# Relation-pass one-hots moved from the Vector to the Scalar engine, link preparation unrolled from that loop, and soft-pass one-hots read their iota from PSUM

A Trainium2 kernel in raw Bass, reviewed for correctness before it was run.

## The reference

~~~python
import numpy as np
import jax
import jax.numpy as jnp
def _softmax(x, axis=-1):
    return jax.nn.softmax(x, axis=axis)
def _gelu(x):
    return jax.nn.gelu(x, approximate=True)
def _silu(x):
    return jax.nn.silu(x)
def _sigmoid(x):
    return jax.nn.sigmoid(x)
def _layernorm(x, axis=-1, eps=1e-05):
    m = jnp.mean(x, axis=axis, keepdims=True)
    v = jnp.var(x, axis=axis, keepdims=True)
    return (x - m) / jnp.sqrt(v + eps)
def _scatter_add(tgt, idx, src, axis=0):
    return tgt.at[idx].add(src)
def _segment_sum(src, seg, n):
    return jax.ops.segment_sum(src, seg, n)
kernel_name = 'mk_gnn_preln_d4_gnn_r32_447097'
def setup_inputs(seed: int=0):
    np.random.seed(seed)
    _w = jnp.asarray
    def _rec_inputs():
        import jax
        import jax.numpy as jnp
        _gk = jax.random.key(seed)
        x = -0.000202 + 1 * jax.random.normal(jax.random.fold_in(_gk, 1), (3125, 128), jnp.float32)
        src = jax.random.randint(jax.random.fold_in(_gk, 2), (100000,), 0, 3125, jnp.int32)
        dst = jnp.minimum((3125 * jax.random.uniform(jax.random.fold_in(_gk, 3), (100000,)) ** 2.0).astype(jnp.int32), 99999)
        _o = jnp.argsort(dst, stable=True)
        src = src[_o]
        dst = dst[_o]
        edge_attr_32 = 0.000196303 + 1.00016 * jax.random.normal(jax.random.fold_in(_gk, 12), (100000, 32), jnp.float32)
        edge_type_8 = jax.random.randint(jax.random.fold_in(_gk, 14), (100000,), 0, 8, jnp.int32)
        edge_weight = jax.random.uniform(jax.random.fold_in(_gk, 15), (100000,), jnp.float32, 0.0, 0.999999)
        return (x, src, dst, edge_attr_32, edge_type_8, edge_weight)
    x, src, dst, edge_attr_32, edge_type_8, edge_weight = _rec_inputs()
    def _L0_gnn_setup():
        import jax, jax.numpy as jnp
        import numpy as np
        N, F, H, E = (50000, 128, 128, 25000)
        BN_EPS = 1e-05
        key = jax.random.key(seed)
        k1, k2, k3, k4, k5, k6 = jax.random.split(key, 6)
        return {'feature': jax.random.normal(k1, (N, F), dtype=jnp.float32), 'weight': jax.random.normal(k2, (F, H), dtype=jnp.float32) * (1.0 / np.sqrt(H)), 'bias': jax.random.normal(k3, (H,), dtype=jnp.float32) * (1.0 / np.sqrt(H)), 'bn_gamma': jnp.ones((H,), dtype=jnp.float32), 'bn_beta': jnp.zeros((H,), dtype=jnp.float32), 'edge_weight': jax.random.uniform(k4, (E,), dtype=jnp.float32), 'edge_row': jax.random.randint(k5, (E,), 0, N, dtype=jnp.int32), 'edge_col': jax.random.randint(k6, (E,), 0, N, dtype=jnp.int32)}
    _L0_gnn_all = _L0_gnn_setup()
    _L0_gnn_in = {k: v for k, v in _L0_gnn_all.items() if k in ('weight', 'bias', 'bn_gamma', 'bn_beta')}
    del _L0_gnn_all
    def _L1_gnn_setup():
        import jax, jax.numpy as jnp
        import numpy as np
        N_NODES = 50000
        N_EDGES = 25000
        IN_FEAT = 128
        OUT_FEAT = 128
        NUM_REL = 8
        key = jax.random.key(seed)
        k_h, k_w, k_s, k_d, k_r = jax.random.split(key, 5)
        h = jax.random.normal(k_h, (N_NODES, IN_FEAT), dtype=jnp.float32)
        gain = float(np.sqrt(2.0))
        bound = gain * float(np.sqrt(6.0 / (IN_FEAT + OUT_FEAT)))
        weight = jax.random.uniform(k_w, (NUM_REL, IN_FEAT, OUT_FEAT), dtype=jnp.float32, minval=-bound, maxval=bound)
        src = jax.random.randint(k_s, (N_EDGES,), 0, N_NODES, dtype=jnp.int64)
        dst = jax.random.randint(k_d, (N_EDGES,), 0, N_NODES, dtype=jnp.int64)
        rel = jax.random.randint(k_r, (N_EDGES,), 0, NUM_REL, dtype=jnp.int64)
        return {'h': h, 'weight': weight, 'src': src, 'dst': dst, 'rel': rel}
    _L1_gnn_all = _L1_gnn_setup()
    _L1_gnn_in = {k: v for k, v in _L1_gnn_all.items() if k in ('weight',)}
    del _L1_gnn_all
    def _L2_gnn_setup():
        import jax, jax.numpy as jnp
        import numpy as np
        N_NODES = 50000
        N_EDGES = 18750
        CHANNELS = 128
        HEADS = 8
        key = jax.random.key(seed)
        k1, k2, k3 = jax.random.split(key, 3)
        x = jax.random.normal(k1, (N_NODES, CHANNELS), dtype=jnp.float32)
        edge_index = jax.random.randint(k2, (2, N_EDGES), 0, N_NODES, dtype=jnp.int32)
        att = jax.random.normal(k3, (HEADS, 2 * (CHANNELS // HEADS)), dtype=jnp.float32)
        return {'x': x, 'edge_index': edge_index, 'att': att}
    _L2_gnn_all = _L2_gnn_setup()
    _L2_gnn_in = {k: v for k, v in _L2_gnn_all.items() if k in ('att',)}
    del _L2_gnn_all
    def _L3_gnn_setup():
        import jax, jax.numpy as jnp
        import numpy as np
        N_NODES = 50000
        N_EDGES = 25000
        IN_F = 128
        OUT_F = 128
        HEADS = 8
        HEAD_DIM = OUT_F // HEADS
        EDGE_F = 32
        key = jax.random.key(seed)
        ks = jax.random.split(key, 14)
        s = lambda fan_in: 1.0 / np.sqrt(fan_in)
        return {'node_features': jax.random.normal(ks[0], (N_NODES, IN_F), jnp.float32), 'edge_index': jax.random.randint(ks[1], (2, N_EDGES), 0, N_NODES, jnp.int64), 'edge_features': jax.random.normal(ks[2], (N_EDGES, EDGE_F), jnp.float32), 'Wq': jax.random.uniform(ks[3], (IN_F, OUT_F), jnp.float32, -s(IN_F), s(IN_F)), 'bq': jnp.zeros((OUT_F,), jnp.float32), 'Wk': jax.random.uniform(ks[4], (IN_F, OUT_F), jnp.float32, -s(IN_F), s(IN_F)), 'bk': jnp.zeros((OUT_F,), jnp.float32), 'Wv': jax.random.uniform(ks[5], (IN_F, OUT_F), jnp.float32, -s(IN_F), s(IN_F)), 'bv': jnp.zeros((OUT_F,), jnp.float32), 'We': jax.random.uniform(ks[6], (EDGE_F, HEADS), jnp.float32, -s(EDGE_F), s(EDGE_F)), 'be': jnp.zeros((HEADS,), jnp.float32), 'Wo': jax.random.uniform(ks[7], (OUT_F, OUT_F), jnp.float32, -s(OUT_F), s(OUT_F)), 'bo': jnp.zeros((OUT_F,), jnp.float32)}
    _L3_gnn_all = _L3_gnn_setup()
    _L3_gnn_in = {k: v for k, v in _L3_gnn_all.items() if k in ('Wq', 'bq', 'Wk', 'bk', 'Wv', 'bv', 'We', 'be', 'Wo', 'bo')}
    del _L3_gnn_all
    return {'x': x, 'src': src, 'dst': dst, 'edge_attr_32': edge_attr_32, 'edge_type_8': edge_type_8, 'edge_weight': edge_weight, 'L0_gnn_weight': _L0_gnn_in['weight'], 'L0_gnn_bias': _L0_gnn_in['bias'], 'L0_gnn_bn_gamma': _L0_gnn_in['bn_gamma'], 'L0_gnn_bn_beta': _L0_gnn_in['bn_beta'], 'L1_gnn_weight': _L1_gnn_in['weight'], 'L2_gnn_att': _L2_gnn_in['att'], 'L3_gnn_Wq': _L3_gnn_in['Wq'], 'L3_gnn_bq': _L3_gnn_in['bq'], 'L3_gnn_Wk': _L3_gnn_in['Wk'], 'L3_gnn_bk': _L3_gnn_in['bk'], 'L3_gnn_Wv': _L3_gnn_in['Wv'], 'L3_gnn_bv': _L3_gnn_in['bv'], 'L3_gnn_We': _L3_gnn_in['We'], 'L3_gnn_be': _L3_gnn_in['be'], 'L3_gnn_Wo': _L3_gnn_in['Wo'], 'L3_gnn_bo': _L3_gnn_in['bo']}
def reference(x, src, dst, edge_attr_32, edge_type_8, edge_weight, L0_gnn_weight, L0_gnn_bias, L0_gnn_bn_gamma, L0_gnn_bn_beta, L1_gnn_weight, L2_gnn_att, L3_gnn_Wq, L3_gnn_bq, L3_gnn_Wk, L3_gnn_bk, L3_gnn_Wv, L3_gnn_bv, L3_gnn_We, L3_gnn_be, L3_gnn_Wo, L3_gnn_bo):
    import jax
    import jax.numpy as jnp
    def _L0_gnn_ref(feature, weight, bias, bn_gamma, bn_beta, edge_weight, edge_row, edge_col):
        import jax, jax.numpy as jnp
        import numpy as np
        N, F, H, E = (50000, 128, 128, 25000)
        BN_EPS = 1e-05
        xw = feature @ weight
        msgs = edge_weight[:, None] * xw[edge_col]
        agg = jax.ops.segment_sum(msgs, edge_row, num_segments=feature.shape[0])
        new_feature = agg + bias
        mean = jnp.mean(new_feature, axis=0)
        var = jnp.var(new_feature, axis=0)
        new_feature = (new_feature - mean) * jax.lax.rsqrt(var + BN_EPS) * bn_gamma + bn_beta
        new_feature = jax.nn.relu(new_feature)
        return feature + new_feature
    def _L1_gnn_ref(h, weight, src, dst, rel):
        import jax, jax.numpy as jnp
        import numpy as np
        N_NODES = 50000
        N_EDGES = 25000
        IN_FEAT = 128
        OUT_FEAT = 128
        NUM_REL = 8
        n_nodes = h.shape[0]
        hw = jnp.einsum('ni,rio->nro', h, weight)
        msg = hw[src, rel]
        out = jax.ops.segment_sum(msg, dst, num_segments=n_nodes)
        return out
    def _L2_gnn_ref(x, edge_index, att):
        import jax, jax.numpy as jnp
        import numpy as np
        N_NODES = 50000
        N_EDGES = 18750
        CHANNELS = 128
        HEADS = 8
        src, dst = (edge_index[0], edge_index[1])
        n = x.shape[0]
        h = att.shape[0]
        d = att.shape[1] // 2
        x_src = x[src].reshape(-1, h, d)
        x_dst = x[dst].reshape(-1, h, d)
        a_src, a_dst = (att[:, :d], att[:, d:])
        alpha = jnp.einsum('ehd,hd->eh', x_src, a_src) + jnp.einsum('ehd,hd->eh', x_dst, a_dst)
        alpha = jnp.where(alpha >= 0, alpha, 0.2 * alpha)
        seg_max = jax.ops.segment_max(alpha, dst, num_segments=n)
        seg_max = jnp.maximum(seg_max, 0.0)
        alpha = jnp.exp(alpha - seg_max[dst])
        seg_sum = jax.ops.segment_sum(alpha, dst, num_segments=n)
        alpha = alpha / jnp.maximum(seg_sum[dst], 1e-10)
        weighted = x_src * alpha[..., None]
        out = jax.ops.segment_sum(weighted, dst, num_segments=n)
        return out.reshape(n, -1)
    def _L3_gnn_ref(node_features, edge_index, edge_features, Wq, bq, Wk, bk, Wv, bv, We, be, Wo, bo):
        import jax, jax.numpy as jnp
        import numpy as np
        N_NODES = 50000
        N_EDGES = 25000
        IN_F = 128
        OUT_F = 128
        HEADS = 8
        HEAD_DIM = OUT_F // HEADS
        EDGE_F = 32
        n_nodes = node_features.shape[0]
        n_edges = edge_index.shape[1]
        sources, targets = (edge_index[0], edge_index[1])
        scale = HEAD_DIM ** (-0.5)
        Q = (node_features @ Wq + bq).reshape(n_nodes, HEADS, HEAD_DIM)
        K = (node_features @ Wk + bk).reshape(n_nodes, HEADS, HEAD_DIM)
        V = (node_features @ Wv + bv).reshape(n_nodes, HEADS, HEAD_DIM)
        Q_t = Q[targets]
        K_s = K[sources]
        V_s = V[sources]
        scores = jnp.sum(Q_t * K_s, axis=-1) * scale
        scores = scores + (edge_features @ We + be)
        max_s = jax.ops.segment_max(scores, targets, num_segments=n_nodes)
        scores = scores - max_s[targets]
        exp_s = jnp.exp(scores)
        denom = jax.ops.segment_sum(exp_s, targets, num_segments=n_nodes) + 1e-10
        probs = exp_s / denom[targets]
        weighted_V = probs[:, :, None] * V_s
        aggregated = jax.ops.segment_sum(weighted_V.reshape(n_edges, -1), targets, num_segments=n_nodes)
        return aggregated @ Wo + bo
    edge_index = jnp.stack([src, dst])
    h = jnp.maximum(_layernorm(x, axis=-1), 0.0)
    x = x + _L0_gnn_ref(h, L0_gnn_weight, L0_gnn_bias, L0_gnn_bn_gamma, L0_gnn_bn_beta, edge_weight, src, dst)
    h = jnp.maximum(_layernorm(x, axis=-1), 0.0)
    x = x + _L1_gnn_ref(h, L1_gnn_weight, src, dst, edge_type_8)
    h = jnp.maximum(_layernorm(x, axis=-1), 0.0)
    x = x + _L2_gnn_ref(h, edge_index, L2_gnn_att)
    h = jnp.maximum(_layernorm(x, axis=-1), 0.0)
    x = x + _L3_gnn_ref(h, edge_index, edge_attr_32, L3_gnn_Wq, L3_gnn_bq, L3_gnn_Wk, L3_gnn_bk, L3_gnn_Wv, L3_gnn_bv, L3_gnn_We, L3_gnn_be, L3_gnn_Wo, L3_gnn_bo)
    return x
_drawn_inputs = setup_inputs
def setup_inputs(seed=0):
    import zlib
    import numpy as np
    out = dict(_drawn_inputs(seed))
    spreads = {'L0_gnn_bn_gamma': (1.0, 0.2),
     'L0_gnn_bn_beta': (0.0, 0.1),
     'L3_gnn_bq': (0.0, 0.8),
     'L3_gnn_bk': (0.0, 0.8),
     'L3_gnn_bv': (0.0, 0.8),
     'L3_gnn_be': (0.0, 0.8),
     'L3_gnn_bo': (0.0, 0.8)}
    factors = {'edge_attr_32': 8.0,
     'L0_gnn_bias': 8.0,
     'L3_gnn_Wq': 8.0,
     'L3_gnn_Wk': 8.0,
     'L3_gnn_Wv': 3.835,
     'L3_gnn_We': 8.0,
     'L3_gnn_Wo': 3.94}
    for name, (base, spread) in spreads.items():
        noise = np.random.default_rng([zlib.crc32(name.encode()), seed]).standard_normal(out[name].shape)
        drawn = base * np.exp(spread * noise) if base else spread * noise
        out[name] = jnp.asarray(drawn.astype(out[name].dtype))
    for name, factor in factors.items():
        out[name] = (out[name] * factor).astype(out[name].dtype)
    return out
~~~

## The kernel before

This version passed the check below.

Parts that the change does not touch are left out, as marked.

~~~python
import concourse.bass as bass
from concourse import mybir
from contextlib import ExitStack
F32 = mybir.dt.float32
BF16 = mybir.dt.bfloat16
I32 = mybir.dt.int32
ALU = mybir.AluOpType
ACT = mybir.ActivationFunctionType
AXX = mybir.AxisListType.X
ENG = mybir.EngineType
P = 128
N = 3125
F = 128
E = 100000
EF = 32
NREL = 8
HEADS = 8
HD = F // HEADS
NB = -(-N // P)
NBX = NB + 1
NLAST = N - (NB - 1) * P
NLAST16 = 48
EP = 125
EP16 = 112
EC = E // EP
REC = 16
D_, S_, T_, W_, POS_, EE_ = 0, 1, 2, 3, 4, 8
NKEY = 64
PADKEY = NKEY * NKEY - 1
BODY = 16
QUAD = 4
HALF = 8
T = -(-(E // P + 1 + NB) // BODY) * BODY
BODIES = T // BODY
FL = P + 1
CE = BODIES * FL
BIG = 1e30
LN_EPS = 1e-5
ATT = 16
ATT_BUFS = 5
ATT_STEPS = 2 * ATT_BUFS
ATT_ROUNDS = EC // ATT // ATT_STEPS
GROUPS = P * EC // P
MG_T = E // P
TC = -(-T // P)
MSG = F + 1
PLACES = P * T
NQ = T // QUAD
NH = T // HALF
T_FULL = -(-(E // P + 1 + NB - 1) // HALF) * HALF
NQ_FULL = T_FULL // QUAD
NH_FULL = T_FULL // HALF
RING = 6
SPAN = RING * HALF
QUADS = SPAN // QUAD
DEEP = 4
HOTS = 8
TURNED = 5
TURN_AHEAD = 3
ENDS = 6
AHEAD = 3
ROUNDS = T // SPAN
CHUNKS = SPAN // BODY
SETS = -(-BODIES // QUAD)
N_BASES = BODIES * (QUAD + 1)
REL_BUFS = 7
SET_AT = 4
END_AT = SET_AT + 4 * SETS + 4
LATER = REL_BUFS + 1
N_FIRST = 1 + QUAD
N_CONSTS = 5 + 7 + 1 + 2 * HEADS
assert EP * EC == E and EC % (2 * ATT * ATT_BUFS) == 0 and NB % 2 == 1 and T * REC * 4 <= 56 * 1024
assert SPAN * 2 * F + QUAD * F + 2 * QUAD * HEADS <= T * REC and SPAN * (F + 1) + AHEAD * HALF + (TURNED + HOTS) * QUAD * F <= T * REC and ROUNDS * SPAN == T and RING % 2 == RING % AHEAD == 0
assert BODY * HEADS == P and CHUNKS == 3
def gnn(nc, a, out):
    ctx = ExitStack()
    with ctx:
        def sb(name, shape, dt=F32):
            return ctx.enter_context(nc.sbuf_tensor(name, shape, dt))
        def sem(name):
            return ctx.enter_context(nc.semaphore(name))
        def dram(name, shape, dt=F32):
            return nc.dram_tensor(name, shape, dt, kind="Internal").ap()
        rec = dram("rec", [P * EC, REC])
# ... lines 85 to 92 left out
        X = sb("X", [P, NB, F])
# ... lines 94 to 148 left out
        banks = ctx.enter_context(nc.psum_tensor("banks", [P, 8, QUAD * P], F32))
# ... lines 150 to 153 left out
        N_OH = AHEAD * HALF * P
# ... lines 155 to 159 left out
        H = work[:, 0:NB * F].rearrange("p (b f) -> p b f", f=F)
# ... lines 161 to 188 left out
        sc_ring = arena[:, spare + 3 * P:spare + 6 * P].rearrange("p (c w) -> p c w", c=CHUNKS)
        spare += 6 * P
        ends_sel = arena[:, spare:spare + 2 * BODY].rearrange("p (a t) -> p a t", a=2)
        ends_in = arena[0:HEADS, spare + 2 * BODY:spare + 4 * BODY].rearrange("p (a t) -> p a t", a=2)
        carry = arena[0:HEADS, spare + 4 * BODY:spare + 6 * BODY + 1]
        carry_col = arena[:, spare + 6 * BODY + 2:spare + 6 * BODY + 4]
        rescale = arena[0:HEADS, spare + 6 * BODY + 4:spare + 6 * BODY + 7]
        flat_attr = attr[:, :, :, :].rearrange("p a b c -> p (a b c)")
        oht_ring = flat_attr[:, 0:2 * QUAD * P].rearrange("p (r q c) -> p r q c", q=QUAD, c=P)
        carry_exp = flat_attr[0:HEADS, 2 * QUAD * P:2 * QUAD * P + 2 * P].rearrange("p (a k) -> p a k", a=2)
        links = [flat_attr[0:HEADS, 1280 + i * T // 2:1280 + (i + 1) * T // 2].bitcast(BF16) for i in range(3)]
        first_local = flat_attr[0:HEADS, 1280 + 3 * T // 2:1280 + 3 * T // 2 + BODIES]
        turn_bank = psA[:, 0:2, :].rearrange("p a b -> p (a b)")
        link_bank = psA[:, 2:4, :].rearrange("p a b -> p (a b)")
        quad_sums = psA[:, 4:8, 0:F + HEADS]
        quad_bases = maps[:, 0:N_BASES].rearrange("p (c v) -> p c v", v=QUAD + 1)
        scan_in = [onehot[:, 0, 4 * i:4 * i + 4, :] for i in range(2)]
        scan_id = [onehot[:, 1, 4 * i:4 * i + 4, :] for i in range(2)]
        ids_row = [onehot[0:HEADS, 2, :, :].rearrange("p a b -> p (a b)")[:, 0:T],
                   onehot[0:HEADS, 0, :, :].rearrange("p a b -> p (a b)")[:, 0:T]]
        same_row = [onehot[0:HEADS, 1, :, :].rearrange("p a b -> p (a b)")[:, 0:T],
                    flat_acc_0[0:HEADS, T:2 * T]]
        rel_oh = arena[:, N_OH:N_OH + REL_BUFS * QUAD * P].rearrange("p (q j c) -> p q j c", j=QUAD, c=P)
        spare_bank = banks[:, 7, :]
        stage0 = 2 * NB * F
        rel_stage = work[:, stage0:stage0 + 2 * NREL * F].rearrange("p (r w) -> p r w", r=2)
        kv_stage = rel_stage[:, :, 0:2 * F]
        dst_i = scores[:, 0:EC].bitcast(I32)
        src_i = scores[:, EC:2 * EC].bitcast(I32)
        typ_i = scores[:, 2 * EC:3 * EC].bitcast(I32)
        w_in = scores[:, 3 * EC:4 * EC]
# ... lines 220 to 241 left out
        place_t2 = idx_a[:, 0:T]
        def bc(ap, n):
            return ap.rearrange("p (k o) -> p k o", o=1).to_broadcast([ap.shape[0], ap.shape[1], n])
        def rep(ap, n):
            return ap.rearrange("p (o k) -> p o k", o=1).to_broadcast([ap.shape[0], n, ap.shape[1]])
        def blocks_of(engine, row, first, n, top=NB):
            _, regs = nc.values_load_multi_w_load_instructions(
                maps[row:row + 1, bass.ds(first, n)], engines=[engine], min_val=0, max_val=top,
# ... lines 250 to 311 left out
        tile_ends = sem("tile_ends")
        ends_copied = sem("ends_copied")
        tile_ends_rdy = sem("tile_ends_rdy")
        sc_turned = sem("sc_turned")
        ends_rdy = sem("ends_rdy")
        ends_mm = sem("ends_mm")
        carry_rdy = sem("carry_rdy")
        carry_mm = sem("carry_mm")
        diff_rdy = sem("diff_rdy")
        diff_turned = sem("diff_turned")
        rescale_exp = sem("rescale_exp")
        rescale_rdy = sem("rescale_rdy")
        rescale_turned = sem("rescale_turned")
        scaled = sem("scaled")
        src_sub = sem("src_sub")
        centred = sem("centred")
        squared = sem("squared")
        ln_var = sem("ln_var")
        ln_sd = sem("ln_sd")
        h_rdy = sem("h_rdy")
        h_t = sem("h_t")
        h_t_sb = sem("h_t_sb")
        h_mm = sem("h_mm")
        h_out = sem("h_out")
        h_out_act = sem("h_out_act")
        tab_out = [sem(f"tab_out{i}") for i in range(2)]
        msgs_done = sem("msgs_done")
        bn_in = sem("bn_in")
        bn_mm = sem("bn_mm")
        bn_var = sem("bn_var")
        bn_sd = sem("bn_sd")
# ... lines 343 to 394 left out
        def _(sp):
# ... lines 396 to 434 left out
            for h in range(RING, NH_FULL):
                sp.wait_ge(agg, at_agg["0b"] + (h - RING + 1) * HALF)
                load_half(h * HALF, h % RING)
            for b in range(NB):
# ... lines 439 to 456 left out
        def _(pool):
# ... lines 458 to 534 left out
            for q in range(NQ_FULL):
                if q >= QUADS:
                    pool.wait_ge(agg, at_agg["1"] + QUAD * (q + 1) - SPAN)
                for t in range(QUAD * q, QUAD * (q + 1)):
                    nc.gpsimd.indirect_dma_start(
                        row_ring[:, t % SPAN, :], None, rel_table,
                        bass.IndirectOffsetOnAxis(ap=idx_b[:, t:t + 1], axis=0)).then_inc(quad_in[q % QUADS], 16)
            for n, table, ring in ((2, gat_table, gat_ring), (3, kv_table, kv_ring)):
                if n == 2:
# ... lines 544 to 549 left out
                for q in range(NQ_FULL):
                    if q >= QUADS:
                        pool.wait_ge(agg, at_agg[f"{n}"] + QUAD * (q + 1) - SPAN)
                    for t in range(QUAD * q, QUAD * (q + 1)):
                        nc.gpsimd.indirect_dma_start(
                            ring[:, t % SPAN, :], None, table,
                            bass.IndirectOffsetOnAxis(ap=idx_a[:, t:t + 1], axis=0)).then_inc(quad_in[q % QUADS], 16)
        @block.scalar
        def _(act):
            act.dma_start(X[:, 0:NB - 1, :], a["x"][0:(NB - 1) * P, :].rearrange("(b p) f -> p b f", p=P))\
                .then_inc(x_in, 16)
            act.wait_ge(pads_set, 2)
            for rows in (slice(0, NLAST16), slice(NLAST16, NLAST)):
                act.dma_start(X[rows, NB - 1, :], a["x"][(NB - 1) * P:N, :][rows, :]).then_inc(x_in, 16)
            act.dma_start(w0[:], a["L0_gnn_weight"]).then_inc(first_in, 16)
            for i in range(QUAD):
                act.dma_start(we_blk[EF * i:EF * (i + 1), HEADS * i:HEADS * (i + 1)], a["L3_gnn_We"])\
                    .then_inc(first_in, 16)
            def load(dst, src):
                act.dma_start(dst, src).then_inc(consts_in, 16)
            def load_consts():
                load(w_rel[:], a["L1_gnn_weight"].rearrange("r i o -> i r o"))
# ... lines 572 to 578 left out
                for h in range(HEADS):
                    for i in range(2):
                        load(att_col[HD * h:HD * (h + 1), i:i + 1],
                             a["L2_gnn_att"][h, HD * i:HD * (i + 1)].rearrange("(n o) -> n o", o=1))
            def squares(at):
                for i in range(2):
                    act.wait_ge(centred, at + i + 1)
                    nc.scalar.activation(H2[:, nodes_part(i), :], H[:, nodes_part(i), :], ACT.Square)\
                        .then_inc(squared, 1)
            def std(n):
                squares(squares_at[n])
                act.wait_ge(ln_var, n)
                nc.scalar.activation(col[:, 4, :], col[:, 3, :], ACT.Sqrt).then_inc(ln_sd, 1)
            def transpose_out(n, b):
                act.wait_ge(h_t, n * NB + b + 1)
                nc.scalar.activation(hT[:, b % 2, :], psT[:, b % 2, 0, :], ACT.Copy).then_inc(h_t_sb, 1)
            def soft_out(n, ex):
                ph = f"{n}"
                def turn_out(q):
                    act.wait_ge(tr_done, at_turn[ph] + q + 1)
                    nc.scalar.activation(oht_ring[:, q % 2, :, :], psT[:, q % 2, :, :], ACT.Copy).then_inc(oht_rdy, 1)
                def body(i, k, q, linking):
                    done = at_chunk[ph] + i
                    if linking and k == 3:
                        act.wait_ge(diff_turned, done)
                        nc.scalar.activation(ex((i - 1) % CHUNKS),
                                             link_bank[:, 64:64 + P].rearrange("p (t h) -> p t h", h=HEADS),
                                             ACT.Exp, scale=-1.0).then_inc(ex_rdy, 1)
                    if q + 2 < NQ_FULL:
                        turn_out(q + 2)
                    if linking and k == 2:
                        act.wait_ge(diff_rdy, done)
                        nc.scalar.activation(rescale[:, 1:2], rescale[:, 0:1], ACT.Exp, scale=-1.0)\
                            .then_inc(rescale_exp, 1)
# ... lines 613 to 618 left out
            for b in range(NB):
                if b + 1 < NB:
                    transpose_out(0, b + 1)
                act.wait_ge(h_mm, b + 1)
                nc.scalar.activation(nodes[:, b, :], pout(b)[:, 0:F], ACT.Copy).then_inc(h_out, 1)
            act.wait_ge(work_zero, 1)
            def attr_out(g, i):
                act.wait_ge(attr_t, g * ATT_STEPS + (i + 1))
                if not isinstance(g, int) or i >= 2:
                    act.wait_ge(attr_mm, g * ATT_STEPS + (i - 1))
                nc.scalar.activation(onehot_t[:, i % 2, :, 0:EP], psT[:, i % 2, :, 0:EP], ACT.Copy)\
                    .then_inc(attr_t_sb, 1)
            def biases_out(g, i):
                act.wait_ge(attr_mm, g * ATT_STEPS + (i + 1))
                nc.scalar.activation(recs[0:EP, bass.ds(g * (ATT_STEPS * ATT) + i * ATT, ATT), EE_:EE_ + HEADS],
                                     psG[0:EP, i % 2, 0, :].rearrange("p (c h) -> p c h", h=HEADS), ACT.Copy)\
# ... lines 635 to 640 left out
            for q in range(NQ_FULL):
                act.wait_ge(tr_done, q + 1)
                if q >= TURNED:
                    act.wait_ge(got, q - TURNED + 1)
                nc.scalar.activation(onehot_tq[:, q % TURNED, :, :], ps_turn[q % DEEP], ACT.Copy).then_inc(oht_rdy, 1)
            squares(squares_at["bn"])
            act.wait_ge(bn_var, 1)
            nc.scalar.activation(bn[:, 2, :], bn[:, 1, :], ACT.Sqrt).then_inc(bn_sd, 1)
            std(2)
            transpose_out(1, 0)
            for b in range(NB):
                if b + 1 < NB:
                    transpose_out(1, b + 1)
                act.wait_ge(h_mm, NB + b + 1)
                if b >= 2:
                    act.wait_ge(tab_out[b % 2], 16 * (b // 2))
                nc.scalar.activation(rel_stage[:, b % 2, 0:512], pout(b)[:, 0:512], ACT.Copy)\
                    .then_inc(h_out_act, 1)
            for m in range(SETS):
                act.wait_ge(ids_turned, m + 1)
                nc.scalar.activation(scan_id[m % 2], spare_bank.rearrange("p (j c) -> p j c", c=P), ACT.Copy).then_inc(ids_copied, 1)
            std(3)
            for b in range(NB):
                transpose_out(2, b)
            soft_out(2, lambda c: gat_ring[:, BODY * c:BODY * (c + 1), F:F + HEADS])
            std(4)
            for b in range(NB):
                transpose_out(3, b)
            soft_out(3, lambda c: kv_ring[:, BODY * c:BODY * (c + 1), F - HEADS:F])
            for b in range(NB):
                transpose_out(4, b)
        @block.tensor
        def _(pe):
            def node_products(n, weights):
                pe.wait_ge(h_rdy, n + 1)
                nc.tensor.transpose(psT[:, 0, 0, :], H[:, 0, :], ident).then_inc(h_t, 1)
                for b in range(NB):
                    if b + 1 < NB:
                        nc.tensor.transpose(psT[:, (b + 1) % 2, 0, :], H[:, b + 1, :], ident).then_inc(h_t, 1)
                    pe.wait_ge(h_t_sb, n * NB + b + 1)
                    if b >= 2:
# ... lines 682 to 690 left out
            def soft_pass(n, rows, width, sum_rows):
                ph = f"{n}"
                def turn(q):
                    pe.wait_ge(oh_rdy, at_oh[ph] + q + 1)
                    for j in range(QUAD):
                        ins = nc.tensor.transpose(psT[:, q % 2, j, :], span_oh[:, q % QUADS, j, :], ident)
# ... lines 697 to 709 left out
                def sum_quad(q, places):
                    pe.wait_ge(added, at_added[ph] + QUAD * q)
                    zero_sums(True)
                    pe.wait_ge(wgt_rdy, NQ_FULL * (n - 2) + q + 1)
                    for j in range(QUAD):
                        nc.tensor.matmul(quad_sums[:, bass.ds(places[j], 1), :], span_oh[:, q % QUADS, j, :],
                                         sum_rows(QUAD * (q % QUADS) + j), start=False, stop=False)
                    zero_sums(False).then_inc(agg, QUAD)
                held = {"blocks": blocks_of(ENG.PE, 0, 0, BODY)}
                def body(i, k, q, linking):
                    done = at_chunk[ph] + i
                    if linking and k == 0:
                        pe.wait_ge(quad_rdy, at_quad[ph] + min(q, NQ_FULL))
                        pe.wait_ge(diff_rdy, done - 1)
                        nc.tensor.transpose(turn_bank[:, 0:P], sc_ring[:, (i - 1) % CHUNKS, :], ident).then_inc(sc_turned, 1)
                    if q + 2 < NQ_FULL:
                        turn(q + 2)
# ... lines 727 to 747 left out
                    if linking and k == 2:
                        pe.wait_ge(diff_rdy, done)
                        nc.tensor.transpose(link_bank[:, 64:64 + P], seg_a, ident).then_inc(diff_turned, 1)
                    if linking and k == 3:
                        pe.wait_ge(rescale_rdy, done)
# ... lines 753 to 785 left out
            for m in range(2):
                for i in range(2):
                    nc.tensor.matmul(base_ps[0:NBX, 2, 2 * m + i:2 * m + i + 1], cum[:, m, i:i + NBX],
                                     ones[:, 0:1], start=True, stop=True)
            nc.tensor.matmul(base_ps[:, 1, 0:2], ones[:], vio[:, 2:4], start=True, stop=True).then_inc(base_mm, 1)
            pe.wait_ge(map_col, 1)
            nc.tensor.matmul(base_ps[0:NBX, 2, 0:2], lower[0:NBX, 0:NBX], n_tiles[:], start=True, stop=True)\
# ... lines 793 to 834 left out
            def turn(q):
                pe.wait_ge(oh_rdy, q + 1)
                if q >= DEEP:
                    pe.wait_ge(oht_rdy, q - DEEP + 1)
# ... lines 839 to 843 left out
            for q in range(NQ_FULL):
# ... lines 845 to 854 left out
                ins.then_inc(got, 1)
            pe.wait_ge(quad_rdy, NQ_FULL)
            zero_blocks(True)
            for h in range(NH_FULL):
                if h % 2 == 0:
                    blocks = blocks_of(ENG.PE, 32, HALF * h, BODY)
                pe.wait_ge(oh_rdy, at_oh["0b"] + h + 1)
                pe.wait_ge(msg_in[h % RING], 16 * (h // RING + 1))
                for j in range(HALF):
                    ins = nc.tensor.matmul(block_sums[:, bass.ds(blocks[HALF * (h % 2) + j], 1), :],
                                           onehot[:, h % AHEAD, j, :], msg_seq[:, h % RING, j, 0:F],
                                           start=False, stop=False)
                ins.then_inc(agg, HALF)
            zero_blocks(False).then_inc(sums_done, 1)
            for i, src in enumerate((H, H2)):
                if i == 0:
                    pe.wait_ge(bn_in, 1)
                for b in range(NB):
                    if i == 1 and b in (0, nodes_part(1).start):
                        pe.wait_ge(squared, squares_at["bn"] + (1 if b == 0 else 2))
                    k = NLAST if b == NB - 1 else P
                    ins = nc.tensor.matmul(psG[:, 0, 0, :], ones[0:k, :], src[0:k, b, :],
# ... lines 877 to 886 left out
            def spread_ends(i):
                row, half = (0, 0, P - 1, P - 1, 0)[i], slice((i % 2) * (T // 2), (i % 2 + 1) * (T // 2))
                pe.wait_ge(ids_copied, SETS)
                pe.wait_ge(ends_copied, i)
                what = dst_id[:, half] if i < 4 else dst_local[:, 0:T:BODY]
                nc.tensor.matmul(spare_bank[0:HEADS, 0:what.shape[1]], ident[:, row:row + 1].to_broadcast([P, HEADS]), what,
                                 start=True, stop=True).then_inc(tile_ends, 1)
            pe.wait_ge(h_out, 2 * NB)
            pe.wait_ge(h_out_act, NB)
            zero_blocks(True)
            for q in range(NQ_FULL):
                if q % QUAD == 0:
# ... lines 899 to 901 left out
                    if 0 <= q - END_AT < 20:
                        spread_ends((q - END_AT) // 4)
                pe.wait_ge(oh_rdy, at_oh["1"] + q + 1)
                pe.wait_ge(quad_in[q % QUADS], 16 * QUAD * (q // QUADS + 1))
                for j in range(QUAD):
                    ins = nc.tensor.matmul(block_sums[:, bass.ds(blocks[QUAD * (q % QUAD) + j], 1), :],
                                           rel_oh[:, q % REL_BUFS, j, :], row_ring[:, (QUAD * q + j) % SPAN, :],
                                           start=False, stop=False)
                ins.then_inc(agg, QUAD)
            zero_blocks(False).then_inc(sums_done, 1)
            node_products(2, [att_blk[:]])
# ... lines 913 to 917 left out
        def _(dve):
            V = nc.vector
            def drain():
                dve.drain()
            def layernorm(n):
# ... lines 923 to 929 left out
                        .then_inc(centred, 1)
                for i in range(2):
                    dve.wait_ge(squared, squares_at[n] + i + 1)
                    V.tensor_reduce(col[:, 2, nodes_part(i)], H2[:, nodes_part(i), :], AXX, ALU.add)
                drain()
                V.tensor_scalar(col[:, 3, :], col[:, 2, :], 1.0 / F, LN_EPS, ALU.mult, ALU.add).then_inc(ln_var, 1)
                dve.wait_ge(ln_sd, n)
                V.reciprocal(col[:, 5, :], col[:, 4, :])
                drain()
                V.scalar_tensor_tensor(H, H, 0.0, bc(col[:, 5, :], F), ALU.max, ALU.mult).then_inc(h_rdy, 1)
            def block_out(n, b, put):
                dve.wait_ge(h_mm, n * NB + b + 1)
                put(b, pout(b)).then_inc(h_out, 1)
            def soft_pass(n, f0, weights, score):
                ph, d0 = f"{n}", (F if f0 == 0 else 0)
                def hot(q):
                    V.tensor_tensor(span_oh[:, q % QUADS, :, :], rep(iota[:, :], QUAD),
                                    bc(dst_local[:, QUAD * q:QUAD * q + QUAD], P), ALU.is_equal).then_inc(oh_rdy, 1)
                def segments(ch):
                    dve.wait_ge(sc_turned, ch + (at_chunk[ph] + 1))
                    starts = flags[:, ch * FL:(ch + 1) * FL]
                    V.tensor_tensor_scan(seg_a, starts[:, 0:P], turn_bank[:, 0:P], -BIG, ALU.add, ALU.max)
                    drain()
                    V.tensor_tensor_scan(seg_b[:, ::-1], starts[:, 1:FL][:, ::-1], seg_a[:, ::-1], -BIG, ALU.add, ALU.max)
                    drain()
                    V.tensor_tensor(ends_sel, rep(tile_sel[:], 2), bc(seg_b[:, ::P - 1], BODY), ALU.mult)\
                        .then_inc(ends_rdy, 1)
                def carries(ch):
                    dve.wait_ge(ends_mm, ch + (at_chunk[ph] + 1))
                    lk, through, back = (row[:, ch * BODY:(ch + 1) * BODY] for row in links)
                    V.tensor_tensor(ends_in[:, 1, :], link_bank[0:HEADS, BODY:2 * BODY], lk, ALU.add)
                    V.tensor_tensor(ends_in[:, 0, 0:BODY - 1], link_bank[0:HEADS, 1:BODY], lk[:, 0:BODY - 1], ALU.add)
# ... lines 962 to 999 left out
                def scale_first(ch, block):
                    dve.wait_ge(rescale_turned, ch + (at_chunk[ph] + 1))
                    dve.wait_ge(added, ch * BODY + at_added[ph])
                    by = link_bank[:, 192:192 + HEADS]
                    rows = acc[:, bass.ds(block, 1), f0:f0 + F].rearrange("p o (h d) -> p (o h) d", d=HD)
                    V.tensor_tensor(rows, rows, bc(by, HD), ALU.mult).then_inc(scaled, 1)
                    den = acc[:, bass.ds(block, 1), d0:d0 + HEADS]
                    V.tensor_tensor(den, den, by.rearrange("p (o h) -> p o h", o=1), ALU.mult).then_inc(scaled, 1)
                def add_quad(q, base):
                    dve.wait_ge(agg, q * QUAD + (at_agg[ph] + QUAD))
                    dve.wait_ge(added, q * QUAD + at_added[ph])
                    at = acc[:, bass.ds(base, QUAD), :]
                    V.tensor_tensor(at, at, quad_sums, ALU.add).then_inc(added, QUAD)
                held = {}
                def body(i, k, q, linking):
                    if q + 3 < NQ_FULL:
                        if q + 3 >= QUADS:
                            dve.wait_ge(agg, at_agg[ph] + QUAD * (q + 4 - QUADS))
                        hot(q + 3)
                    if 0 <= q - 9 < NQ_FULL:
                        if k == 1:
                            held["bases"] = blocks_of(ENG.DVE, 96, (i - 2) * (QUAD + 1), QUAD, NBX - QUAD)
                            if i > 2:
                                dve.wait_ge(scaled, at_scaled[ph] + 2 * (i - 2))
                        add_quad(q - 9, held["bases"][(k - 1) % 4])
                    if k == 0 and i > 2:
                        scale_first(i - 2, blocks_of(ENG.DVE, 96, (i - 3) * (QUAD + 1) + QUAD, 1)[0])
                    if 0 <= q - 8 < NQ_FULL:
                        dve.wait_ge(ex_rdy, at_chunk[ph] + i - 1)
                        rows, ex = weights(QUAD * ((q - 8) % QUADS))
                        rows = rows.rearrange("p s (h d) -> p s h d", d=HD)
                        V.tensor_tensor(rows, rows, ex.rearrange("p s (h o) -> p s h o", o=1)
                                        .to_broadcast([P, QUAD, HEADS, HD]), ALU.mult).then_inc(wgt_rdy, 1)
                    if q < NQ_FULL:
                        dve.wait_ge(got, at_got[ph] + q + 1)
                        dve.wait_ge(quad_in[q % QUADS], 16 * QUAD * (at_in[ph] * quad_turns[q % QUADS] + q // QUADS + 1))
                        score(q, sc_ring[:, i % CHUNKS, QUAD * HEADS * k:QUAD * HEADS * (k + 1)])
                    if linking:
                        pieces[k](i - 1)
                V.memset(carry[:, :], -BIG)
                drain()
                for q in range(3):
                    hot(q)
                steps(body)
                dve.wait_ge(added, at_added[ph] + T_FULL)
            def shares(eps_op, f0):
                den, d0 = H2[:, :, 0:HEADS], (F if f0 == 0 else 0)
                V.tensor_scalar(den, acc[:, 0:NB, d0:d0 + HEADS], 1e-10, None, eps_op)
                drain()
                V.reciprocal(den, den)
                drain()
                V.tensor_tensor(H.rearrange("p b (h d) -> p b h d", d=HD),
                                acc[:, 0:NB, f0:f0 + F].rearrange("p b (h d) -> p b h d", d=HD),
                                den.rearrange("p b (h o) -> p b h o", o=1).to_broadcast([P, NB, HEADS, HD]), ALU.mult)\
                    .then_inc(acc_used, 1)
            V.memset(dst_i, PADKEY)
            V.memset(src_i, PADKEY).then_inc(pads_set, 1)
            V.memset(X[:, NB - 1, :], 0.0)
# ... lines 1058 to 1285 left out
            def hot_deep(q):
                if q >= HOTS:
                    dve.wait_ge(tr_done, q - HOTS + 1)
                V.tensor_tensor(onehot_q[:, q % HOTS, :, :], rep(iota[:, :], QUAD),
                                bc(dst_local[:, QUAD * q:QUAD * q + QUAD], P), ALU.is_equal).then_inc(oh_rdy, 1)
            for q in range(HOTS - 1):
                hot_deep(q)
            for q in range(NQ_FULL):
# ... lines 1294 to 1297 left out
                if q >= QUADS:
                    dve.wait_ge(quad_out[q % QUADS], 16 * QUAD * (q // QUADS))
                V.tensor_tensor(msg_ring[:, k:k + QUAD, 0:F], ps_got[q % DEEP],
                                bc(weight[:, QUAD * q:QUAD * q + QUAD], F), ALU.mult)
# ... lines 1302 to 1305 left out
            def prepare(h):
# ... lines 1307 to 1311 left out
                dve.wait_ge(src_sub, h + 1)
                V.tensor_tensor(onehot[:, b, :, :], rep(iota[:, :], HALF), bc(local, P), ALU.is_equal).then_inc(oh_rdy, 1)
            dve.wait_ge(oh_rdy, at_oh["0b"])
            prepare(0)
            prepare(1)
            prepare(2)
            for h in range(AHEAD, NH_FULL):
                dve.wait_ge(agg, at_agg["0b"] + HALF * (h - AHEAD + 1))
                prepare(h)
            dve.wait_ge(sums_done, 1)
            V.tensor_tensor(H, block_sums[:, 0:NB, :], rep(vecs[:, 0, :], NB), ALU.add).then_inc(bn_in, 1)
            dve.wait_ge(bn_mm, 1)
            V.tensor_scalar(bn[:, 0, :], psG[:, 0, 0, :], 1.0 / N, None, ALU.mult)
# ... lines 1325 to 1349 left out
            def widen(m):
                k = min(QUAD, BODIES - QUAD * m)
                V.tensor_copy(scan_in[m % 2][:, 0:k, :].rearrange("p a (t h) -> p (a t) h", h=HEADS),
                              bc(dst_id[:, QUAD * BODY * m:BODY * (QUAD * m + k)], HEADS)).then_inc(ids_wide, 1)
            def compare_ids(m):
                k = min(QUAD, BODIES - QUAD * m)
                dve.wait_ge(ids_copied, m + 1)
                V.tensor_tensor(fl_c[:, QUAD * m:QUAD * m + k, 1:P], scan_id[m % 2][:, 0:k, 1:P],
                                scan_id[m % 2][:, 0:k, 0:P - 1], ALU.not_equal)
                if m + 2 < SETS:
                    widen(m + 2)
            def set_links():
                drain()
                firsts, lasts = ids_row
                linked, whole = same_row
                V.tensor_tensor(whole, firsts, lasts, ALU.is_equal)
                V.tensor_tensor(linked[:, 0:T - 1], lasts[:, 0:T - 1], firsts[:, 1:T], ALU.is_equal)
                V.memset(linked[:, T - 1:T], 0.0)
                drain()
                V.tensor_tensor(firsts, linked, whole, ALU.mult)
                V.tensor_tensor(lasts[:, 0:T - 1], linked[:, 0:T - 1], whole[:, 1:T], ALU.mult)
                V.memset(lasts[:, T - 1:T], 0.0)
                drain()
                for row, to in ((linked, links[0]), (firsts, links[1]), (lasts, links[2])):
                    V.tensor_scalar(to, row, -1.0, BIG, ALU.add, ALU.mult)
                drain()
                V.memset(vio[:, 0:1], 0.0).then_inc(links_set, 1)
            fl_c = flags[:, 0:CE].rearrange("p (j e) -> p j e", e=FL)
            widen(0)
            widen(1)
            for q in range(NQ_FULL):
                at = q - LATER
                if 0 <= at - SET_AT < 4 * SETS and q % 4 == 0:
                    compare_ids((at - SET_AT) // 4)
                if at == END_AT - 3:
                    V.memset(fl_c[:, :, 0:1], 0.0)
                    V.memset(fl_c[:, :, P:FL], 0.0)
                    V.tensor_reduce(tile_sel[:], ident.rearrange("p (t h) -> p t h", h=HEADS), AXX, ALU.add)
                    V.tensor_reduce(head_sel[:], ident.rearrange("p (t h) -> p h t", h=HEADS), AXX, ALU.add)
                    drain()
                    V.tensor_scalar(flags[:, 0:CE], flags[:, 0:CE], -BIG, None, ALU.mult)
                if 0 <= at - END_AT < 20 and q % 4 == 0:
                    i = (at - END_AT) // 4
                    to = ids_row[i // 2][:, (i % 2) * (T // 2):(i % 2 + 1) * (T // 2)] if i < 4 else first_local
                    dve.wait_ge(tile_ends, i + 1)
                    V.tensor_copy(to, spare_bank[0:HEADS, 0:to.shape[1]]).then_inc(ends_copied, 1)
                if at == END_AT + 20:
                    set_links()
                if at == END_AT + 24:
                    V.tensor_tensor(sc_t, sc_t, rep(be[:], T), ALU.add)
                if q >= REL_BUFS:
                    dve.wait_ge(agg, at_agg["1"] + QUAD * (q - REL_BUFS + 1))
                V.tensor_tensor(rel_oh[:, q % REL_BUFS, :, :], rep(iota[:, :], QUAD),
                                bc(dst_local[:, QUAD * q:QUAD * q + QUAD], P), ALU.is_equal).then_inc(oh_rdy, 1)
            dve.wait_ge(sums_done, 2)
            V.tensor_tensor(X[:, :, :], X[:, :, :], block_sums[:, 0:NB, :], ALU.add)
            drain()
            layernorm(3)
            def gat_out(b, ps):
                V.tensor_copy(H2[:, b, 0:HEADS], ps[:, 0:HEADS])
                return V.tensor_copy(s_dst[:, b, :], ps[:, HEADS:2 * HEADS])
            for b in range(NB):
                block_out(2, b, gat_out)
            def gat_score(q, to):
                r = q % QUADS
                raw = raws[:, q % 2, :].rearrange("p (s h) -> p s h", h=HEADS)
                V.tensor_tensor(raw, psG[:, q % 2, :, 0:HEADS], gat_ring[:, QUAD * r:QUAD * r + QUAD, F:F + HEADS], ALU.add)\
                    .then_inc(sum_rdy, 1)
                dve.wait_ge(sum_rdy, q + 1)
# ... lines 1419 to 1432 left out
            for b in range(NB):
                block_out(3, b, kv_out)
            def kv_score(q, to):
                r, raw = q % QUADS, raws[:, q % 2, :]
                V.tensor_tensor(prod.rearrange("p (s w) -> p s w", w=F), psG[:, q % 2, :, :],
                                kv_ring[:, QUAD * r:QUAD * r + QUAD, 0:F], ALU.mult).then_inc(prod_rdy, 1)
                dve.wait_ge(prod_rdy, q + 1)
                V.tensor_reduce(raw, prod.rearrange("p (s d) -> p s d", d=HD), AXX, ALU.add).then_inc(sum_rdy, 1)
                dve.wait_ge(sum_rdy, NQ_FULL + q + 1)
                V.scalar_tensor_tensor(to, raw, float(HD) ** -0.5, scores[:, QUAD * HEADS * q:QUAD * HEADS * (q + 1)],
                                       ALU.mult, ALU.add).then_inc(quad_rdy, 1)
            soft_pass(3, HEADS, lambda s: (kv_ring[:, s:s + QUAD, F:2 * F], kv_ring[:, s:s + QUAD, F - HEADS:F]), kv_score)
            shares(ALU.add, HEADS)
            drain()
            V.tensor_tensor(X[:, :, :], X[:, :, :], rep(vecs[:, 6, :], NB), ALU.add).then_inc(h_rdy, 1)
            for b in range(NB):
                block_out(4, b, lambda b, ps: V.tensor_tensor(X[:, b, :], X[:, b, :], ps[:, 0:F], ALU.add))
_INS = ["x", "src", "dst", "edge_attr_32", "edge_type_8", "edge_weight", "L0_gnn_weight", "L0_gnn_bias",
        "L0_gnn_bn_gamma", "L0_gnn_bn_beta", "L1_gnn_weight", "L2_gnn_att", "L3_gnn_Wq", "L3_gnn_bq",
        "L3_gnn_Wk", "L3_gnn_bk", "L3_gnn_Wv", "L3_gnn_bv", "L3_gnn_We", "L3_gnn_be", "L3_gnn_Wo", "L3_gnn_bo"]
def kernel(**inputs):
# ... lines 1454 to 1458 left out
    for name in _INS:
        arr = np.ascontiguousarray(inputs[name])
        arrays[f"in_{name}"] = arr
        args[name] = nc.dram_tensor(f"in_{name}", arr.shape, mybir.dt.from_np(arr.dtype), kind="ExternalInput").ap()
    out = nc.dram_tensor("out_x", (N, F), F32, kind="ExternalOutput").ap()
# ... lines 1464 to 1467 left out
~~~

## The change

In the relation pass, the Scalar engine now builds each quad of one-hot tiles in two steps, |dst_local − iota| and then relu(1 − that). The Vector engine is left to run the id comparisons, the tile-end copies and the link rows straight through. In the two softmax passes the Vector engine compares against a copy of iota held in an unused part of a PSUM bank. It keeps the SBUF copy only for the step in which TensorE writes that bank.

~~~diff
--- before.py
+++ after.py
@@ -65,9 +65,8 @@
 N_BASES = BODIES * (QUAD + 1)
 REL_BUFS = 7
 SET_AT = 4
 END_AT = SET_AT + 4 * SETS + 4
-LATER = REL_BUFS + 1
 N_FIRST = 1 + QUAD
 N_CONSTS = 5 + 7 + 1 + 2 * HEADS
 assert EP * EC == E and EC % (2 * ATT * ATT_BUFS) == 0 and NB % 2 == 1 and T * REC * 4 <= 56 * 1024
 assert SPAN * 2 * F + QUAD * F + 2 * QUAD * HEADS <= T * REC and SPAN * (F + 1) + AHEAD * HALF + (TURNED + HOTS) * QUAD * F <= T * REC and ROUNDS * SPAN == T and RING % 2 == RING % AHEAD == 0
@@ -200,8 +199,9 @@
         first_local = flat_attr[0:HEADS, 1280 + 3 * T // 2:1280 + 3 * T // 2 + BODIES]
         turn_bank = psA[:, 0:2, :].rearrange("p a b -> p (a b)")
         link_bank = psA[:, 2:4, :].rearrange("p a b -> p (a b)")
         quad_sums = psA[:, 4:8, 0:F + HEADS]
+        iota_bank = banks[:, 0, P:2 * P]
         quad_bases = maps[:, 0:N_BASES].rearrange("p (c v) -> p c v", v=QUAD + 1)
         scan_in = [onehot[:, 0, 4 * i:4 * i + 4, :] for i in range(2)]
         scan_id = [onehot[:, 1, 4 * i:4 * i + 4, :] for i in range(2)]
         ids_row = [onehot[0:HEADS, 2, :, :].rearrange("p a b -> p (a b)")[:, 0:T],
@@ -323,8 +323,9 @@
         rescale_rdy = sem("rescale_rdy")
         rescale_turned = sem("rescale_turned")
         scaled = sem("scaled")
         src_sub = sem("src_sub")
+        apart_rdy = sem("apart_rdy")
         centred = sem("centred")
         squared = sem("squared")
         ln_var = sem("ln_var")
         ln_sd = sem("ln_sd")
@@ -655,11 +656,30 @@
                 if b >= 2:
                     act.wait_ge(tab_out[b % 2], 16 * (b // 2))
                 nc.scalar.activation(rel_stage[:, b % 2, 0:512], pout(b)[:, 0:512], ACT.Copy)\
                     .then_inc(h_out_act, 1)
-            for m in range(SETS):
+            def apart(q):
+                if q >= REL_BUFS:
+                    act.wait_ge(agg, at_agg["1"] + QUAD * (q - REL_BUFS + 1))
+                for t in range(QUAD * q, QUAD * q + QUAD):
+                    ins = nc.scalar.activation(rel_oh[:, q % REL_BUFS, t % QUAD, :], iota[:, :], ACT.Abs,
+                                               bias=dst_local[:, t:t + 1], scale=-1.0)
+                ins.then_inc(apart_rdy, 1)
+            def together(q):
+                act.wait_ge(apart_rdy, q + 1)
+                nc.scalar.activation(rel_oh[:, q % REL_BUFS, :, :], rel_oh[:, q % REL_BUFS, :, :], ACT.Relu,
+                                     bias=ones[:, 0:1], scale=-1.0).then_inc(oh_rdy, 1)
+            def copy_ids(m):
                 act.wait_ge(ids_turned, m + 1)
                 nc.scalar.activation(scan_id[m % 2], spare_bank.rearrange("p (j c) -> p j c", c=P), ACT.Copy).then_inc(ids_copied, 1)
+            apart(0)
+            for q in range(NQ_FULL):
+                if q + 1 < NQ_FULL:
+                    apart(q + 1)
+                together(q)
+                at = q - SET_AT - QUAD
+                if 0 <= at < QUAD * SETS and at % QUAD == 0:
+                    copy_ids(at // QUAD)
             std(3)
             for b in range(NB):
                 transpose_out(2, b)
             soft_out(2, lambda c: gat_ring[:, BODY * c:BODY * (c + 1), F:F + HEADS])
@@ -941,10 +961,10 @@
                 dve.wait_ge(h_mm, n * NB + b + 1)
                 put(b, pout(b)).then_inc(h_out, 1)
             def soft_pass(n, f0, weights, score):
                 ph, d0 = f"{n}", (F if f0 == 0 else 0)
-                def hot(q):
-                    V.tensor_tensor(span_oh[:, q % QUADS, :, :], rep(iota[:, :], QUAD),
+                def hot(q, row):
+                    V.tensor_tensor(span_oh[:, q % QUADS, :, :], rep(row, QUAD),
                                     bc(dst_local[:, QUAD * q:QUAD * q + QUAD], P), ALU.is_equal).then_inc(oh_rdy, 1)
                 def segments(ch):
                     dve.wait_ge(sc_turned, ch + (at_chunk[ph] + 1))
                     starts = flags[:, ch * FL:(ch + 1) * FL]
@@ -1014,9 +1034,9 @@
                 def body(i, k, q, linking):
                     if q + 3 < NQ_FULL:
                         if q + 3 >= QUADS:
                             dve.wait_ge(agg, at_agg[ph] + QUAD * (q + 4 - QUADS))
-                        hot(q + 3)
+                        hot(q + 3, iota[:, :] if k == 0 and i else iota_bank)
                     if 0 <= q - 9 < NQ_FULL:
                         if k == 1:
                             held["bases"] = blocks_of(ENG.DVE, 96, (i - 2) * (QUAD + 1), QUAD, NBX - QUAD)
                             if i > 2:
@@ -1036,11 +1056,12 @@
                         score(q, sc_ring[:, i % CHUNKS, QUAD * HEADS * k:QUAD * HEADS * (k + 1)])
                     if linking:
                         pieces[k](i - 1)
                 V.memset(carry[:, :], -BIG)
+                V.tensor_copy(iota_bank, iota[:, :])
                 drain()
                 for q in range(3):
-                    hot(q)
+                    hot(q, iota_bank)
                 steps(body)
                 dve.wait_ge(added, at_added[ph] + T_FULL)
             def shares(eps_op, f0):
                 den, d0 = H2[:, :, 0:HEADS], (F if f0 == 0 else 0)
@@ -1376,32 +1397,22 @@
                 V.memset(vio[:, 0:1], 0.0).then_inc(links_set, 1)
             fl_c = flags[:, 0:CE].rearrange("p (j e) -> p j e", e=FL)
             widen(0)
             widen(1)
-            for q in range(NQ_FULL):
-                at = q - LATER
-                if 0 <= at - SET_AT < 4 * SETS and q % 4 == 0:
-                    compare_ids((at - SET_AT) // 4)
-                if at == END_AT - 3:
-                    V.memset(fl_c[:, :, 0:1], 0.0)
-                    V.memset(fl_c[:, :, P:FL], 0.0)
-                    V.tensor_reduce(tile_sel[:], ident.rearrange("p (t h) -> p t h", h=HEADS), AXX, ALU.add)
-                    V.tensor_reduce(head_sel[:], ident.rearrange("p (t h) -> p h t", h=HEADS), AXX, ALU.add)
-                    drain()
-                    V.tensor_scalar(flags[:, 0:CE], flags[:, 0:CE], -BIG, None, ALU.mult)
-                if 0 <= at - END_AT < 20 and q % 4 == 0:
-                    i = (at - END_AT) // 4
-                    to = ids_row[i // 2][:, (i % 2) * (T // 2):(i % 2 + 1) * (T // 2)] if i < 4 else first_local
-                    dve.wait_ge(tile_ends, i + 1)
-                    V.tensor_copy(to, spare_bank[0:HEADS, 0:to.shape[1]]).then_inc(ends_copied, 1)
-                if at == END_AT + 20:
-                    set_links()
-                if at == END_AT + 24:
-                    V.tensor_tensor(sc_t, sc_t, rep(be[:], T), ALU.add)
-                if q >= REL_BUFS:
-                    dve.wait_ge(agg, at_agg["1"] + QUAD * (q - REL_BUFS + 1))
-                V.tensor_tensor(rel_oh[:, q % REL_BUFS, :, :], rep(iota[:, :], QUAD),
-                                bc(dst_local[:, QUAD * q:QUAD * q + QUAD], P), ALU.is_equal).then_inc(oh_rdy, 1)
+            for m in range(SETS):
+                compare_ids(m)
+            V.memset(fl_c[:, :, 0:1], 0.0)
+            V.memset(fl_c[:, :, P:FL], 0.0)
+            V.tensor_reduce(tile_sel[:], ident.rearrange("p (t h) -> p t h", h=HEADS), AXX, ALU.add)
+            V.tensor_reduce(head_sel[:], ident.rearrange("p (t h) -> p h t", h=HEADS), AXX, ALU.add)
+            drain()
+            V.tensor_scalar(flags[:, 0:CE], flags[:, 0:CE], -BIG, None, ALU.mult)
+            for i in range(5):
+                to = ids_row[i // 2][:, (i % 2) * (T // 2):(i % 2 + 1) * (T // 2)] if i < 4 else first_local
+                dve.wait_ge(tile_ends, i + 1)
+                V.tensor_copy(to, spare_bank[0:HEADS, 0:to.shape[1]]).then_inc(ends_copied, 1)
+            set_links()
+            V.tensor_tensor(sc_t, sc_t, rep(be[:], T), ALU.add)
             dve.wait_ge(sums_done, 2)
             V.tensor_tensor(X[:, :, :], X[:, :, :], block_sums[:, 0:NB, :], ALU.add)
             drain()
             layernorm(3)
~~~

## The check

The check is the build for the chip, then a run in the instruction-level simulator with its race detector on. The run must end, and the outputs must be finite and agree with the reference within bounds. The ways it can end:

A. it passes
B. a data race: two accesses to the same memory (SBUF, PSUM or DRAM) that nothing orders, a PSUM bank conflict among them
C. a semaphore race: a wait that different increments can meet, or an increment or clear that is not ordered with a wait and can change what the wait sees
D. deadlock or hang: instructions wait on each other for ever, whether the build finds the cycle, the simulator stops, or the run times out
E. NaN or inf turns up in an output or on the way
F. wrong values: finite, but they differ from the reference by more than the check allows
G. a read of memory that was never written or still holds another tile's data, or an access out of bounds
H. the build refuses the kernel: no space, an operand or instruction that the hardware rules do not allow, or a check of the builder such as low-precision accumulation
I. the chip stops the program with an error

## The review, before the run

**One-hot values.** `apart` gives |dst_local − iota| and `together` gives relu(1 − that). For integer locals this is exactly 1 on a match and 0 otherwise, and padding outside 0..127 gives 0. `dst_local` is also a matmul operand beside `ident`, like `dst_id`, so it should be fp32 and usable as a `[P, 1]` bias. Columns reach 4·201+3 = 807 < T_FULL = 808, the range the old code read.

**`rel_oh`, 7 buffers.** ACT writes, PE reads.
- `apart(q)` for q ≥ 7 waits `agg` for quads 0..q−7, which covers the last reader of slot q % 7.
- The in-place Relu reads what ACT has just written. `act.wait_ge(apart_rdy, q + 1)` orders that, with the increment on the last of four in-order activations.
- The first seven writes have no `agg` wait. ACT is already past `h_mm` for all of product 1, hence past DVE's second `h_rdy` and the 0b pass.
- DVE's `widen(0)` and `widen(1)` touch `onehot`, below N_OH = 3072, and `rel_oh` starts there.

**`oh_rdy`, now two incrementing engines.** ACT adds 202 in phase 1, the same count as before. Its first follows DVE's 0b increments through `ln_var` and `h_rdy`. DVE's next follows `sums_done` 2, which PE raises after waiting for all 202. `h_out` already has two producers in this way.

**Deadlock over the id sets.** SETS = 13.
- PE presumably turns set m at q = 4+4m; those lines are hidden. ACT copies it after `together(8+4m)`.
- If PE at q = 4+4m waits for `ids_copied` ≥ m, ACT must reach `together(4+4m)`, preceded by `apart(5+4m)`. That needs quads through 4m−2, and PE has finished through 4m+3.
- ACT's `ids_turned` wait needs PE at q = 4+4m, whose earlier one-hots exist.
- `spread_ends(0)` at q = 60 needs 13 copies. The last follows `together(56)`, whose `apart(57)` needs quads through 50.
- `tile_ends` and `ends_copied` alternate 1..5 on both sides. No cycle.

**`scan_in`, `scan_id`, `spare_bank`.** `compare_ids(m)` precedes `widen(m+2)`, which gates turn m+2 and then copy m+2, so `scan_id[m % 2]` is not overwritten early. `spread_ends` waits for all copies. The DVE tail keeps its drains before the flag scaling and inside `set_links`.

**DVE's lost `agg` waits.** DVE now learns of PE progress through `ids_copied` and `tile_ends`. `set_links` follows PE reaching q = 76, where it formerly followed 81 quads. Nothing visible is freed between those points. X and the soft-pass writes still wait for `sums_done` 2.

**`iota_bank`, least trusted.** It is `banks[:, 0, P:2*P]`, evidently the half-slot beside `turn_bank[:, 0:P]`, if `psA` occupies the first four banks. The definitions are hidden. The Trainium skill's PSUM page says TensorE writing and VectorE reading one bank and quadrant at once is an error even on disjoint columns, so ordering must hold for the whole bank.
- PE's score transpose at k = 0 waits `quad_rdy` ≥ q. DVE issues `hot(q+2)` before `score(q-1)`, so earlier bank reads are finished.
- At k = 0 with i > 0 DVE uses SBUF iota. It then runs `pieces[0]`, evidently `segments`, which waits `sc_turned`. The k = 1 hot therefore follows the transpose.
- At i = 0 there is no score transpose. The tail at i = 51 has no hot left.
- The copy into the bank follows every `block_out`, so `pout` writes are done, and a drain precedes the first read. It is redone in pass 3, after product 3 overwrites the bank. The next product waits for a later `h_rdy`.
- A transpose's start flag clears bits, not data, per the same skill page. The kernel already packs four transposes into a `psT` bank and reads them together.
- The visible `link_bank` columns (0:32, 64:192, 192:200) lie in bank 1 under this layout, and `hot` has only one PSUM input.

**Build.** One more semaphore. `Abs` and `Relu` with pointer bias are ordinary activations. `LATER` has no remaining visible use.

Chances: A 86%, B 5%, C 1%, D 2%, E 1%, F 2%, G 1%, H 2%, I 0%.

Forecast: A

## The result

The version failed with a data race.

~~~text
RaceCondition: Single-core race (core 0)
WRITE(banks) without proper synchronization with prior op READ(banks) which is DVE instruction #3333, but this WRITE is only synchronized with DVE instructions through #3329.
Prior Instruction I-89127 : DVE TensorTensor out=[dt.float32@work_set+6400:[[13056, 128], [1, 256]]] in=[dt.float32@banks_set+128:[[4096, 128], [1, 256]], dt.float32@vecs_set+512:[[896, 128], [1, 256]]] op=AluOpType.add  update:S[h_out]++1
Current Instruction I-89129 : DVE TensorCopy out=[dt.float32@banks_set+128:[[4096, 128], [1, 128]]] in=[dt.float32@iota_set:[[128, 128], [1, 128]]] 
~~~

## The repair

A later version passed the same check. Against the failing version:

~~~diff
--- before.py
+++ after.py
@@ -1051,18 +1051,19 @@
                         V.tensor_tensor(rows, rows, ex.rearrange("p s (h o) -> p s h o", o=1)
                                         .to_broadcast([P, QUAD, HEADS, HD]), ALU.mult).then_inc(wgt_rdy, 1)
                     if q < NQ_FULL:
                         dve.wait_ge(got, at_got[ph] + q + 1)
                         dve.wait_ge(quad_in[q % QUADS], 16 * QUAD * (at_in[ph] * quad_turns[q % QUADS] + q // QUADS + 1))
                         score(q, sc_ring[:, i % CHUNKS, QUAD * HEADS * k:QUAD * HEADS * (k + 1)])
                     if linking:
                         pieces[k](i - 1)
                 V.memset(carry[:, :], -BIG)
+                dve.wait_ge(h_out, (n + 1) * NB)
                 V.tensor_copy(iota_bank, iota[:, :])
                 drain()
                 for q in range(3):
                     hot(q, iota_bank)
                 steps(body)
                 dve.wait_ge(added, at_added[ph] + T_FULL)
             def shares(eps_op, f0):
                 den, d0 = H2[:, :, 0:HEADS], (F if f0 == 0 else 0)
                 V.tensor_scalar(den, acc[:, 0:NB, d0:d0 + HEADS], 1e-10, None, eps_op)
~~~

## Why

**The fault.** Each softmax pass now writes `iota_bank = banks[:, 0, P:2*P]` with the Vector engine, straight after a loop in which that same engine reads PSUM:

- `block_out(3, b, kv_out)` for b = 0..24 reads `pout(b)`;
- `V.memset(carry[:, :], -BIG)`, which touches only SBUF;
- `V.tensor_copy(iota_bank, iota[:, :])`;
- only then `drain()`.

Between the last read and the copy there is neither a drain nor a wait. The existing `drain()` stands after the copy. It orders the copy before the first `hot(q, iota_bank)` but does nothing to hold the copy back behind the reads that come ahead of it.

**Reading the message.** The prior instruction reads `banks_set+128`, 256 wide, adds 256 columns of `vecs`, and carries `S[h_out]++1`. That is a `block_out`. Its output `work_set+6400` equals `stage0` = 2·25·128, the first row of `kv_stage`, so this is pass 3. It is I-89127 and the copy is I-89129. Only the memset lies between, so this is the last trip of the loop, b = 24.

A `banks` row is 8·512 = 4096 elements, so offset 128 is in bank 0. The read covers columns 128 to 383 and the copy writes columns 128 to 255. Every column that the copy writes is one that the earlier instruction reads. It is a write after a read on one engine, on the same bytes. It is not a bank conflict between engines.

"only synchronized … through #3329" fits two Vector instructions per block. The wait on `h_mm` for b = 24 would imply `h_out` through b = 22, leaving #3330 to #3333 open. The relevant lines of `kv_out` and `node_products` are left out, so this count is an inference.

Pass 2 has the same shape, yet the report names pass 3. `gat_out` reads only columns 0 to 15 of `ps`. If `pout(24)` starts at column 0 of bank 0, those columns miss 128 to 255.

**The repair.** One line, `dve.wait_ge(h_out, (n + 1) * NB)`, goes between the memset and the copy. In pass 3 it waits for 4·25 = 100. The hundredth increment is the one carried by the reading instruction itself, and product 4's increments come much later in Vector order. The wait can therefore be met only when that read has completed, and it orders the actual pair. It cures the fault and does not merely hide it. In pass 2 the same line waits for 75.

Moving the existing `drain()` above the copy would not do, since the `hot` reads need one after it. A second `drain()` ahead of the copy should serve as well, as the file uses drains elsewhere between dependent Vector instructions (not run).

**What had no part in it.** The rest of the change stayed as it was and passed with the repair:

- the `apart` and `together` one-hots on the Scalar engine, with `apart_rdy`;
- the unrolled id and link preparation;
- the choice between `iota` and `iota_bank` at `k == 0`.

## On a chip

Nothing shown proves harm on a chip. The Trainium skill's page "VectorE: DVE Perf Modes" measures stale data for a same-engine read after a write with no semaphore, and says that one intervening instruction removed it; this is a write after a read, with a memset between, which the page does not measure. Were the order to fail, part of the first half of the last block's staged row would be made from iota numbers plus the added `vecs` values; going by how `kv_ring` is read, that half is K, and the V half lies outside the copied columns.

## The review in hindsight

The review named `iota_bank` as the place to trust least, then closed it with the wrong pair of accesses. The step that failed is: "The copy into the bank follows every `block_out`, so `pout` writes are done, and a drain precedes the first read."

That sentence orders TensorE's writes before the copy, and the copy before the `hot` reads. It leaves out the third access, the Vector engine's own reads inside `block_out`. "Follows" there means program order only, and it was taken as enough for one engine.

The printed code showed otherwise. `block_out` hands `pout(b)` to a Vector instruction, and the new `V.tensor_copy` comes after a memset with the `drain()` below it. The same file orders dependent Vector instructions explicitly, as in `dve.wait_ge(sum_rdy, q + 1)`.

The definitions of `pout` and `kv_out` are left out, so the exact columns could not be worked out. The review did state that product 3 "overwrites the bank", which means the readers of product 3 use that bank too. That was reason enough to ask what ends the last read. B was given 5%.

## What to carry to other kernels

When a region that only one engine wrote and another read gains a new writer, list every earlier reader of those bytes, those on the new writer's own engine included. In this hand-synchronised code, program order on the Vector engine did not satisfy the race detector: look for a completion wait or a drain between the last read and the write. Check which side of the new write an existing drain is on, and repeat the check for each pass, because different passes may read different columns of the same bank.
